# A change to a kernel

A Trainium2 kernel in raw Bass. Each change is traced through the code before it is run; then its result is given, and at the end why.

## The inputs

From the reference program:

~~~python
kernel_name = 'mk_xattn_ffn_d1_seqx_r4_db7af0'
~~~

The reference program's inputs, by name, type and shape:

~~~text
x: float32 [8, 256, 256]
ctx_1024: float32 [8, 77, 256]
itok_BxS_0_1023: int32 [8, 256]
itok_BxS2_0_2047: int32 [8, 77]
L0_xattn_q1_w: float32 [256, 256]
L0_xattn_q2_w: float32 [256, 256]
L0_xattn_kv1_w: float32 [512, 256]
L0_xattn_kv2_w: float32 [512, 256]
L0_xattn_proj_w: float32 [256, 256]
L0_xattn_proj_b: float32 [256]
L0_xattn_norm_w: float32 [256]
L0_xattn_lambda_1: float32 [1, 16, 1, 1]
L0_xattn_lambda_2: float32 [1, 16, 1, 1]
L0_ffn_gate_w: float32 [8, 256]
L0_ffn_gate_up_proj: float32 [8, 2048, 256]
L0_ffn_down_proj: float32 [8, 256, 1024]
~~~

## The kernel

This version passes the check below. Parts that the changes do not touch are left out, as marked.

~~~python
from contextlib import ExitStack
import numpy as np
import concourse.bass as bass
from concourse import mybir
F32 = mybir.dt.float32
BF16 = mybir.dt.bfloat16
F16 = mybir.dt.float16
I32 = mybir.dt.int32
U32 = mybir.dt.uint32
ALU = mybir.AluOpType
ACT = mybir.ActivationFunctionType
AX = mybir.AxisListType
P = 128
B, S, D = 8, 256, 256
SK = 77
H, HD = 16, 16
E, FF = 8, 1024
T = B * S
TT = T // P
TPB = S // P
KC = D // P
FC = FF // P
CAP = 512
SUB = CAP // P
NS = (2 * T + E * (CAP - 1)) // CAP
NTP = NS * SUB
# ... lines 27 to 31 left out
KW = BG * SK
W1N, W2N = KC * 2 * FF, FC * D
EW = 2 * (W1N + W2N)
# ... lines 35 to 38 left out
ATT = [*range(EARLY * NCH), E * NCH - 2, E * NCH - 1]
LATE = [(n, half * CH // 2) for n in range(EARLY * NCH, E * NCH - 2) for half in range(2)]
LSTG = 4
UNITS = (2, 10, 1, 1, 2, 1)
NU = sum(UNITS)
FILL = [FC * s + c for s, chunks in enumerate(((3, 4, 5, 6), (3,), (1, 3, 5, 6, 7), (1, 3, 5, 6, 7), (1, 2, 3, 5, 6, 7), (1, 2, 3, 5, 6, 7))) for c in chunks]
FILL_HI = [k - 1 if k >= 2 * FC and k % FC == 1 else k for k in FILL]
# ... lines 46 to 51 stand in the diff
        def sb(name, shape, dt):
            return ctx.enter_context(nc.sbuf_tensor(name, shape, dt))
        def sem(name):
            return ctx.enter_context(nc.semaphore(name))
        WE = sb("WE", [P, E, EW], BF16)
        FB = sb("FB", [P, 26624 // 2], BF16)
        identf = sb("identf", [P, P], F32)
        ident = identf[:, :].bitcast(BF16).rearrange("p (n two) -> p n two", two=2)[:, :, 1]
        slot_tok = sb("slot_tok", [P, NTP], I32)
        slot_w = sb("slot_w", [P, NTP], F32)
        slot_at = sb("slot_at", [1, 2 * NS], I32)
        def carver(flat, limit):
            at = [0]
            def take(n, dt=F32, parts=P):
                size = n * (2 if dt in (BF16, F16) else 4) // 2
                size += size % 2
                v = flat[0:parts, at[0]:at[0] + size]
                at[0] += size
                assert at[0] <= limit, (at[0], limit)
# ... lines 71 to 77 left out
        qst = [big(H * S, BF16).rearrange("p (h q) -> p h q", h=H) for _ in range(2)]
        kst = [big(H * 2 * SK, BF16).rearrange("p (h n) -> p h n", h=H) for _ in range(2)]
        VWP = H * VW + 16
        vp = big(B * VWP).rearrange("p (b n) -> p b n", b=B)
        wq_sb = big(KC * 2 * D).rearrange("p (k n) -> p k n", k=KC)
        bias_bc = big(D)
# ... lines 84 to 89 left out
        x2 = big(TPB * D).rearrange("p (t n) -> p t n", t=TPB)
        xmid = big(TPB * D).rearrange("p (t n) -> p t n", t=TPB)
        x2s = big(TPB * 2 * D, BF16).rearrange("p (t s n) -> p t s n", t=TPB, s=2)
        ql = big(4 * S, BF16).rearrange("p (m n) -> p m n", m=4)
        pj_sb = big(KC * D).rearrange("p (k n) -> p k n", k=KC)
        ots = big(4 * 512).rearrange("p (g n) -> p g n", g=4)
        xa = big(TPB * D).rearrange("p (t n) -> p t n", t=TPB)
        xd = big(TPB * D).rearrange("p (t n) -> p t n", t=TPB)
        mT = big(S, BF16)
        o_ab = big(TPB * 2 * D).rearrange("p (t a n) -> p t a n", t=TPB, a=2)
# ... lines 100 to 107 left out
        xn = att(TPB * D).rearrange("p (t n) -> p t n", t=TPB)
        xnT = att(KC * S).rearrange("p (k n) -> p k n", k=KC)
        qh = att(4 * S, BF16).rearrange("p (m n) -> p m n", m=4)
        wk_sb = setup(KC * 2 * D).rearrange("p (k n) -> p k n", k=KC)
        wv_sb = setup(KC * D).rearrange("p (k n) -> p k n", k=KC)
        ctx_sb = setup(KC * B * SK).rearrange("p (k n) -> p k n", k=KC)
        kh = [setup(4 * KW, BF16).rearrange("p (m n) -> p m n", m=4) for _ in range(2)]
        kl = [setup(4 * KW, BF16).rearrange("p (m n) -> p m n", m=4) for _ in range(2)]
        after = carver(tail, 2 * W1N)
        oT, x2T, sq_junk = after(KC * P), after(KC * P), after(D)
        split = [after(2 * CH, BF16).rearrange("p (s n) -> p s n", s=2) for _ in range(2)]
# ... lines 119 to 121 left out
        r_pad = after(NTP)
# ... lines 123 to 132 left out
        here = tables(2 * TT * NTP, F16).rearrange("p (g n j) -> p g n j", n=NTP, j=JL)
        rtab = rt(2 * TT * 3 * NTP, F16).rearrange("p (g k n j) -> p g k n j", k=3, n=NTP, j=JL)
# ... lines 135 to 137 left out
        r_oh = [te(rt(TT * E)) for _ in range(2)]
        r_tot, r_inc, r_slot, r_part = (et(rt(TT * E)) for _ in range(4))
# ... lines 140 to 145 left out
        r_m1, r_m2, r_top, r_diff, r_exp = (sm(TT) for _ in range(5))
# ... lines 147 to 149 left out
        r_tile, r_pos = (sm(2 * TT, F16).rearrange("p (g j) -> p g j", j=JL) for _ in range(2))
        r_sli, r_tilei, r_posi = sm(2 * TT, I32), sm(2 * TT, I32), sm(2 * TT, I32)
        r_nt, r_end, r_start, r_base, r_inv, r_size, r_gap, r_last = (rt(E) for _ in range(8))
        r_sizei = rt(E, I32)
        r_tab = rt(2 * NTP).rearrange("p (k n) -> p k n", k=2)
        r_free = rt(NTP)
        r_exf, r_lenf = rt(NS), rt(NS)
        r_past, r_here, r_left = (rt(NS * E).rearrange("p (i e) -> p i e", e=E) for _ in range(3))
        ffb = carver(FB[:, :], 13312)
        xg = [ffb(2 * D, BF16) for _ in range(2)]
        xgT = [ffb(4 * CAP, BF16).rearrange("p (c n) -> p c n", c=4) for _ in range(2)]
# ... lines 161 to 167 stand in the diff
        stage = [FB[:, 3072 + 2 * CH * n:3072 + 2 * CH * (n + 1)].bitcast(F32) for n in range(STG)]
        logits = FB[:, 7168:7168 + 2 * TT * E].bitcast(F32).rearrange("p (t e) -> p t e", t=TT)
        banks = ctx.enter_context(nc.psum_tensor("bank", [P, 8, 512], F32))
        bank = [banks[:, i, :] for i in range(8)]
        sc_bank, st_bank, v_bank, ot_bank = bank[0:2], bank[2:4], bank[4:6], bank[4]
        k_bank = [bank[0:4], [*bank[4:6], *bank[2:4]]]
        A5, A6, A7 = bank[5], bank[6], bank[7]
        up_bank, turn_bank = [bank[0:2], bank[2:4]], bank[7]
        first_bank = bank[6], bank[7], bank[5], bank[0]
        def turned_bank(n):
            return turn_bank if n < 2 * NS - 1 else bank[0]
        def y_bank(s, kc):
            return bank[4 + (KC * s + kc) % 3]
# ... lines 181 to 183 left out
        xs = nc.dram_tensor("x_parts", [T + SUB * P, 2 * D], BF16, kind="Internal").ap()
# ... lines 185 to 266 left out
        sil_ready = sem("sil_ready")
        h_ready = sem("h_ready")
        hi_ready = sem("hi_ready")
        lo_ready = sem("lo_ready")
        d_mm = sem("d_mm")
# ... lines 272 to 277 stand in the diff
        qst_in = [[sem(f"qst_in{p}{half}") for half in range(2)] for p in range(2)]
        xm_out = [sem(f"xm_out{p}") for p in range(2)]
        x2_out = [sem(f"x2_out{p}") for p in range(2)]
        stage_in = [sem(f"stage_in{p}") for p in range(STG)]
        split_out = sem("split_out")
        parked_in = sem("parked_in")
        late_in = [sem(f"late_in{p}") for p in range(LSTG)]
        late_hi = sem("late_hi")
        neg_ready = sem("neg_ready")
        diff_mm = sem("diff_mm")
        diff_ready = sem("diff_ready")
        late_lo = sem("late_lo")
        y_out = [sem(f"y_out{p}") for p in range(2)]
        xg_in = [sem(f"xg_in{p}") for p in range(2)]
        xg_first = [sem(f"xg_first{p}") for p in range(2)]
        block = ctx.enter_context(nc.Block())
        PE_PLAN = (
            ("DT", 0, -1), ("S", 2, 0), ("SC", 2, 1), ("S", 3, 0), ("X2", 0, -2), ("SC", 3, 1), ("S", 4, 0), ("S", 5, 0), ("PV", 0, 0),
            ("OT", 0, -1), ("S", 6, 0), ("S", 7, 0), ("SC", 4, 1), ("SC", 5, 1), ("DT", 1, -1), ("PJ", 0, -1), ("SC", 6, 1), ("S", 8, 0),
            ("S", 9, 0), ("SC", 7, 1), ("PV", 1, 0), ("XT", 0, 3), ("LG", 0, -2), ("SC", 8, 1), ("SC", 9, 1), ("X2", 1, -2), ("S", 10, 0),
            ("S", 11, 0), ("SC", 10, 1), ("Q", 0, 3), ("SC", 11, 1), ("OT", 1, -1), ("S", 12, 0), ("PV", 2, 0), ("S", 13, 0), ("PJ", 1, -1),
# ... lines 299 to 329 left out
        def steps(plan, end=None):
            rest = []
            for b in range(B + 3):
                for kind, i, ahead in plan:
                    if FIRST.get(kind, 0) <= b + ahead < B:
                        if end is None or b < B:
# ... lines 336 to 338 left out
            assert end is None or sorted(rest) == sorted(end)
            for kind, n in end or ():
                yield kind, n % TPB, n // TPB
        def keys_written(engine):
            engine.wait_ge(kd_out[0], 16 * 4)
            engine.wait_ge(kd_again, 16 * 2)
            engine.wait_ge(kd_out[1], 16 * 6)
# ... lines 346 to 357 left out
        def parts(n):
            _, o, apart = piece(ATT[n])
# ... lines 360 to 363 left out
        def late_parts(j):
            n, at = LATE[j]
            _, o, apart = piece(n)
            return [WE[:, n // NCH, x + at:x + at + CH // 2] for x in (o, o + apart)]
        def x2T_of(n):
            return oT if n == TT - 1 else x2T
# ... lines 370 to 376 stand in the diff
                if b > 1:
                    sp.wait_ge(xn_ready, 2 * b if b > 2 else 2)
                sp.dma_start(xd if b == 1 else xa, x[b * S:(b + 1) * S, :].rearrange("(t p) n -> p t n", p=P)).then_inc(x1_in if b == 1 else xa_in, 16)
            load_x(0)
            for k in range(KC):
# ... lines 382 to 398 left out
            def load_late(j):
                n, at = LATE[j]
                if j < LSTG:
                    sp.wait_ge(pv_mm, H * B)
                elif j < LSTG + NU:
# ... lines 404 to 406 left out
                if j == NU:
                    sp.wait_ge(xgt_mm, SUB)
                sp.dma_start(late_stage[j % LSTG], piece(n)[0][:, at:at + CH // 2]).then_inc(late_in[j % LSTG], 16)
            def stack_out(dst, r, parts, a, done):
                rows = dst[a, r * HD:(r + 1) * HD].rearrange("d (j half) n -> j d (half n)", half=2)
                src = parts[:, 2 * a:2 * a + 2, :].rearrange("p m n -> p (m n)")
                sp.dma_start(rows, src).then_inc(done, 16)
            def queries_out(b, a):
                if b >= 2:
                    for half in range(2):
                        sp.wait_ge(qst_in[b % 2][half], 32 * (b // 2))
# ... lines 418 to 423 left out
            def keys_in(b, half):
                heads = slice(half * H // 2, (half + 1) * H // 2)
                if b >= 2:
                    sp.wait_ge(st_mm, H * (b - 2) + (half + 1) * H // 2)
                for a in range(2):
                    n = b % BG * SK
                    sp.dma_start(kst[b % 2][64 * a:64 * a + 3 * HD, heads, a * SK:(a + 1) * SK],
                                 kd[b // BG][a, :, heads, n:n + SK]).then_inc(kst_in[b % 2][half], 16)
            def queries_in(b, half):
                heads = slice(half * H // 2, (half + 1) * H // 2)
                sp.wait_ge(qd_out, 96 * (b + 1))
                for a in range(2):
                    sp.dma_start(qst[b % 2][64 * a:64 * a + QROWS, heads, :], qd[b % 2][a, :, heads, :]).then_inc(qst_in[b % 2][half], 16)
# ... lines 437 to 459 left out
            for half in range(2):
                queries_in(0, half)
# ... lines 462 to 472 left out
            for half in range(2):
                keys_in(1, half)
            for n in range(STG, SPLIT_FIRST + STG):
                load_piece(n)
            for half in range(2):
                queries_in(1, half)
            load_x(3)
            sp.wait_ge(zero_ready, 1)
            for i in range(SUB):
# ... lines 482 to 484 left out
            for kind, i, b in steps(SP_PLAN):
# ... lines 486 to 509 left out
                if kind == "W" and piece_of(b, i) is not None and piece_of(b, i) >= SPLIT_FIRST + STG:
                    load_piece(piece_of(b, i))
            for n in range(EARLY * NCH, len(ATT)):
                park_piece(n)
            def turn_tile(s, i):
                c = SUB * s + i
                sp.wait_ge(xg_in[c % 2], 16 * (c // 2))
# ... lines 517 to 522 stand in the diff
                sp.dma_start(WE[:, E - 1, 2 * W1N:EW], wd).then_inc(parked_in, 16)
            due = [FILL[j - NU - LSTG] if j >= NU + LSTG else 0 for j in range(len(LATE))]
            for j in range(LSTG, NU):
                load_late(j)
            for s in range(NS - 1):
                for half in range(2):
                    if s == E - 2 and half == 1:
# ... lines 530 to 535 stand in the diff
        @block.gpsimd
        def _(pool):
            pool_count = [0]
            def step(ins, n=pool_count):
                ins.then_inc(pool_step, 1)
# ... lines 541 to 546 left out
            def lo_part(n, quarter):
# ... lines 548 to 550 left out
                nc.gpsimd.tensor_tensor(lo[:, c], stage[n % STG][:, c], hi[:, c], ALU.subtract).then_inc(w_lo, 1)
            def routing_constants():
# ... lines 553 to 558 left out
                nc.gpsimd.iota(r_pad.rearrange("p (s i) -> p s i", i=SUB), [[0, NS], [P, SUB]], base=T + 1, channel_multiplier=1, allow_small_or_imprecise_dtypes=True).then_inc(rconst_ready, 1)
# ... lines 560 to 566 left out
            def add_epsilon(w, t, src, src_sem, k, mul, eps, done):
                pool.wait_ge(src_sem, k + 1)
                nc.gpsimd.tensor_scalar(veps[:, w, t:t + 1], src, mul, eps, ALU.mult, ALU.add).then_inc(done, 1)
# ... lines 570 to 596 left out
            for kind, i, b in steps(POOL_PLAN):
# ... lines 598 to 600 left out
                if kind == "RM":
                    add_epsilon(2, i, sumsq[:, i:i + 1], ss_ready, TPB * b + i, 1.0 / D, 1e-6, rms_var)
# ... lines 603 to 606 left out
                if kind == "L" and piece_of(b, i // 4) is not None:
# ... lines 608 to 612 left out
            def gather(c):
                if c in (4, 5):
                    pool.wait_ge(xgt_mm, c - 3)
                if c >= 6:
                    pool.wait_ge(xg_turned[c % 2], 16 * (c // 2 - 2))
                pool.indirect_dma_start(out=gathered(c), out_offset=None, in_=xs,
                                        in_offset=bass.IndirectOffsetOnAxis(ap=slot_tok[:, c:c + 1].bitcast(U32), axis=0),
                                        ).then_inc((xg_first if 2 <= c < 4 else xg_in)[c % 2], 16)
            def scatter(c):
                pool.wait_ge(y_ready, c + 1)
                if c >= SUB and c % SUB == 0:
                    for p in range(2):
                        pool.wait_ge(y_out[p], 8 * c)
                pool.indirect_dma_start(out=out, out_offset=bass.IndirectOffsetOnAxis(ap=slot_tok[:, c:c + 1].bitcast(U32), axis=0),
                                        in_=result_tile(c), in_offset=None, compute_op=ALU.add).then_inc(y_out[c % 2], 16)
            for c in range(SUB + 2):
                gather(c)
            for s in range(NS):
                if s + 1 < NS:
                    gather(SUB * (s + 1) + 2)
                    gather(SUB * (s + 1) + 3)
                if s > 0:
                    scatter(SUB * (s - 1))
                    scatter(SUB * (s - 1) + 1)
                if s + 2 < NS:
                    gather(SUB * (s + 2))
                    gather(SUB * (s + 2) + 1)
                if s > 0:
                    scatter(SUB * (s - 1) + 2)
                    scatter(SUB * (s - 1) + 3)
            for i in range(SUB):
                scatter(SUB * (NS - 1) + i)
            for p in range(2):
                pool.wait_ge(y_out[p], 8 * NTP)
        @block.scalar
        def _(act):
            def hi_part(n):
                act.wait_ge(stage_in[n % STG], 16 * (n // STG + 1))
                if n == EARLY * NCH:
                    act.wait_ge(v_ready, B)
                    keys_written(act)
                nc.scalar.activation(parts(n)[0], stage[n % STG], ACT.Copy).then_inc(w_hi, 1)
            def xnT_copy(b):
# ... lines 656 to 658 left out
                nc.scalar.activation(xnT.rearrange("p k n -> p (k n)"), A6[:, :], ACT.Copy).then_inc(xnT_ready, 1)
            def q_hi(b, a):
# ... lines 661 to 663 left out
                nc.scalar.activation(qh[:, 2 * a:2 * a + 2, :].rearrange("p m n -> p (m n)"), (A6, A7)[a][:, :], ACT.Copy).then_inc(qh_ready, 1)
            def mt_copy(b):
# ... lines 666 to 668 left out
                nc.scalar.activation(mT[0:64, :], A6[0:64, 0:S // 2].bitcast(BF16), ACT.Copy).then_inc(mT_ready, 1)
# ... lines 670 to 675 left out
            def ots_copy(b, g):
# ... lines 677 to 679 left out
                nc.scalar.activation(ots[:, g, :], ot_bank[:, :], ACT.Copy).then_inc(ots_ready, 1)
# ... lines 681 to 685 left out
            def oT_copy(n):
# ... lines 687 to 689 left out
                nc.scalar.activation(oT, bank[bank_no("OT", n)][:, 0:KC * P], ACT.Copy).then_inc(oT_ready, 1)
            def x2_hi(b, i):
# ... lines 692 to 694 left out
                nc.scalar.activation(x2s[:, i, 0, :], x2[:, i, :], ACT.Copy).then_inc(x2h_ready, 1)
            def x2T_copy(n):
# ... lines 697 to 699 left out
                elif n > 0:
                    act.wait_ge(lg_mm, n)
                nc.scalar.activation(x2T_of(n), bank[bank_no("X2", n)][:, 0:KC * P], ACT.Copy).then_inc(x2T_ready, 1)
            def keys_hi(n, m):
                act.wait_ge(kv_mm, 4 * n + m + 1)
                nc.scalar.activation(kh[n][:, m, :], k_bank[n][m][:, 0:KW], ACT.Copy, scale=SCALE).then_inc(kh_ready, 1)
            def values(b):
# ... lines 707 to 710 left out
                nc.scalar.activation(v, v_bank[b % 2][0:SK, 0:D].rearrange("p (h d) -> p h d", h=H), ACT.Copy).then_inc(v_ready, 1)
# ... lines 712 to 718 left out
            for a in range(2):
                rows = slice(64 * a, 64 * a + 2 * HD), slice(64 * a + 2 * HD, 64 * a + 3 * HD)
                for to, r in zip(rows, (2 * HD, HD)):
                    act.dma_start(kst[0][to, :, a * SK:(a + 1) * SK], kd[0][a, 0:r, :, 0:SK]).then_inc(kst_in[0][0], 16)
# ... lines 723 to 745 left out
            def late_hi_part(j):
                act.wait_ge(late_in[j % LSTG], 16 * (j // LSTG + 1))
                nc.scalar.activation(late_parts(j)[0], late_stage[j % LSTG], ACT.Copy).then_inc(late_hi, 1)
            def difference(j):
                act.wait_ge(diff_mm, j + 1)
                nc.scalar.activation(late_parts(j)[1], bank[(3, 4)[j % 2]][:, :], ACT.Copy).then_inc(diff_ready, 1)
            keys_written(act)
            for kind, i, b in steps(ACT_PLAN, ACT_END):
# ... lines 754 to 772 left out
                if kind == "H" and piece_of(b, i) is not None:
                    hi_part(piece_of(b, i))
            def xgT_copy(i):
                act.wait_ge(xgt_mm, i + 1)
                nc.scalar.activation(xgT[0][:, :, i * P:(i + 1) * P], first_bank[i][:, 0:2 * P].bitcast(BF16).rearrange("p (c n) -> p c n", c=4),
                                     ACT.Copy).then_inc(xgT_by_act, 1)
# ... lines 779 to 790 left out
            nc.scalar.activation(sq_junk[:, 0:1], sq_junk[:, 1:2], ACT.Silu)
            def silu(k):
                act.wait_ge(g_mm, k + 1)
                if k >= 2:
                    act.wait_ge(lo_ready, k - 1)
# ... lines 796 to 809 stand in the diff
                    k = FC * s + c
                    if k > 0:
# ... lines 812 to 818 stand in the diff
            yT_copy(NS - 1, 0)
        @block.vector
        def _(dve):
            count = [0]
            def step(ins):
                count[0] += 1
                ins.then_inc(dve_step, 1)
# ... lines 826 to 835 left out
            def ln1_norm(b):
                for t in range(TPB):
# ... lines 838 to 840 left out
                    nc.vector.tensor_scalar(xn[:, t, :], x_of(b)[:, t, :], mv[:, 0, t, 0:1], rstd[:, 0, t:t + 1],
                                            ALU.subtract, ALU.mult).then_inc(xn_ready, 1)
# ... lines 843 to 848 left out
            def keys_lo(n, m):
                dve.wait_ge(kh_ready, 4 * n + m + 1)
                nc.vector.scalar_tensor_tensor(out=kl[n][:, m, :], in0=k_bank[n][m][:, 0:KW], scalar=SCALE, in1=kh[n][:, m, :],
                                               op0=ALU.mult, op1=ALU.subtract).then_inc(kl_ready, 1)
# ... lines 853 to 862 left out
            def q_lo(b, a):
                dve.wait_ge(qh_ready, 2 * b + a + 1)
                m = slice(2 * a, 2 * a + 2)
                nc.vector.tensor_tensor(ql[:, m, :].rearrange("p m n -> p (m n)"), (A6, A7)[a][:, :], qh[:, m, :].rearrange("p m n -> p (m n)"),
                                        ALU.subtract).then_inc(ql_ready, 1)
# ... lines 868 to 873 left out
            def negate(b):
# ... lines 875 to 879 left out
                step(nc.vector.tensor_scalar(hi, src, -1.0, None, ALU.mult))
                nc.vector.scalar_tensor_tensor(out=lo, in0=src, scalar=-1.0, in1=hi,
                                               op0=ALU.mult, op1=ALU.subtract).then_inc(mneg_ready, 1)
# ... lines 883 to 899 left out
            for k in range(KC):
                nc.vector.tensor_scalar(pj_sb[:, k, :], pj_sb[:, k, :], normw[:, k:k + 1], None, ALU.mult).then_inc(pj_ready, 1)
# ... lines 902 to 905 left out
            for kind, i, b in steps(DVE_PLAN, DVE_END):
# ... lines 907 to 917 left out
                if kind == "DV":
                    if n == 0:
                        dve.wait_ge(pads_out, 32 * SUB)
# ... lines 921 to 929 left out
                    nc.vector.tensor_tensor(o_sb[:, i, :], o_ab[:, i, 0, :], o_ab[:, i, 1, :], ALU.add).then_inc(o_ready, 1)
                if kind == "P1":
# ... lines 932 to 936 left out
                    nc.vector.scalar_tensor_tensor(out=xmid[:, i, :], in0=bank[bank_no("PJ", n)][:, 0:D], scalar=rstd[:, 2, i:i + 1], in1=xd[:, i, :],
                                                   op0=ALU.mult, op1=ALU.add).then_inc(xm1_ready, 1)
                if kind == "P2":
                    dve.wait_ge(xm1_ready, n + 1)
                    nc.vector.tensor_tensor(xmid[:, i, :], xmid[:, i, :], bias_bc, ALU.add).then_inc(xm_ready, 1)
# ... lines 942 to 944 left out
                if kind == "N2":
# ... lines 946 to 949 left out
                    nc.vector.tensor_scalar(x2[:, i, :], xmid[:, i, :], mv[:, 1, i, 0:1], rstd[:, 1, i:i + 1],
                                            ALU.subtract, ALU.mult).then_inc(x2_ready, 1)
                if kind == "XL":
                    dve.wait_ge(x2h_ready, n + 1)
                    nc.vector.tensor_tensor(x2s[:, i, 1, :], x2[:, i, :], x2s[:, i, 0, :], ALU.subtract).then_inc(x2l_ready, 1)
                if kind == "LC":
                    if n == TT - 5:
                        keys_written(dve)
                        dve.wait_ge(v_ready, B)
                        nc.vector.tensor_scalar(nident, identf[:, :], -1.0, None, ALU.mult).then_inc(neg_ready, 1)
# ... lines 960 to 971 left out
            for c, m in ((0, r_m1), (1, r_m2)):
                step(nc.vector.tensor_reduce(m, prev, AX.X, ALU.max))
                if c == 1:
                    nc.vector.tensor_tensor(r_diff, r_m2, r_m1, ALU.subtract).then_inc(route_d, 1)
# ... lines 976 to 982 left out
            nc.vector.tensor_tensor(r_mask.rearrange("p e t -> p t e"), r_oh[0], r_oh[1], ALU.add).then_inc(route_m, 1)
# ... lines 984 to 1000 left out
            step(nc.vector.tensor_scalar(r_fits, r_fits, float(NS - E), None, ALU.is_le))
            step(nc.vector.tensor_tensor(r_extra, r_extra, bc(r_fits, E), ALU.mult))
            step(nc.vector.tensor_reduce(r_nt, r_extra.rearrange("p j e -> p e j"), AX.X, ALU.max))
            step(nc.vector.tensor_scalar(r_nt, r_nt, 1.0, None, ALU.add))
            step(nc.vector.tensor_tensor_scan(r_end, r_one8, r_nt, 0.0, ALU.mult, ALU.add))
            step(nc.vector.reciprocal(r_inv, r_nt))
            step(nc.vector.tensor_tensor(r_inv, r_inc[:, :, TT - 1], r_inv, ALU.mult))
            step(nc.vector.tensor_scalar(r_sizei, r_inv, 1.0, float(CAP), ALU.add, ALU.min))
            step(nc.vector.tensor_copy(r_size, r_sizei))
            step(nc.vector.reciprocal(r_inv, r_size))
            step(nc.vector.tensor_tensor(r_start, r_end, r_nt, ALU.subtract))
            step(nc.vector.tensor_scalar(r_base, r_start, float(CAP), None, ALU.mult))
            step(nc.vector.tensor_scalar(r_gap, r_size, -1.0, float(CAP), ALU.mult, ALU.add))
            step(nc.vector.scalar_tensor_tensor(out=r_part, in0=r_slot, scalar=0.25, in1=bc(r_inv, TT), op0=ALU.add, op1=ALU.mult))
            step(nc.vector.tensor_scalar(r_parti, r_part, -0.5, None, ALU.add))
            step(nc.vector.tensor_tensor(r_part, r_parti, bc(r_gap, TT), ALU.mult))
            step(nc.vector.tensor_tensor(r_slot, r_slot, bc(r_base, TT), ALU.add))
            step(nc.vector.tensor_tensor(r_slot, r_slot, r_part, ALU.add))
            for c in range(2):
                step(nc.vector.tensor_tensor(r_key, r_oh[c], r_slot.rearrange("p e t -> p t e"), ALU.mult))
                step(nc.vector.tensor_reduce(r_sl[:, c * TT:(c + 1) * TT], r_key, AX.X, ALU.add))
# ... lines 1022 to 1028 left out
            for q in range(RG):
# ... lines 1030 to 1033 left out
                step(nc.vector.tensor_tensor(here[:, g], r_cols[:, 0:NTP, :].unsqueeze(1).broadcast_to([P, G, NTP, JL]), spread(r_tile, NTP), ALU.is_equal))
                nc.vector.tensor_tensor(oneh[:, g], r_cols.unsqueeze(1).broadcast_to([P, G, P, JL]), spread(r_pos, P), ALU.is_equal).then_inc(route_t, 1)
                nc.vector.tensor_tensor(rtab[:, g, 0], here[:, g], spread(r_toks, NTP), ALU.mult).then_inc(route_t, 1)
            dve.wait_ge(route_mm, 2)
            toks = bank[2][:, 0:NTP]
            step(nc.vector.scalar_tensor_tensor(out=r_free, in0=toks, scalar=0.0, in1=r_pad, op0=ALU.is_equal, op1=ALU.mult))
            nc.vector.scalar_tensor_tensor(out=slot_tok[:, :], in0=toks, scalar=-1.0, in1=r_free, op0=ALU.add, op1=ALU.add).then_inc(idx_ready, 1)
            for q in range(RG):
                g = slice(q * G, (q + 1) * G)
                for k, v in ((1, halves(r_wh)), (2, halves(r_wl))):
                    nc.vector.tensor_tensor(rtab[:, g, k], here[:, g], spread(v, NTP), ALU.mult).then_inc(route_w, 1)
            every = lambda v: v.unsqueeze(1).broadcast_to([P, NS, E])
            slot_no = bc(r_iota[:, 0:NS], E)
            step(nc.vector.tensor_tensor(r_past, slot_no, every(r_end), ALU.is_ge))
            step(nc.vector.tensor_reduce(r_exf, r_past, AX.X, ALU.add))
            step(nc.vector.tensor_scalar(slot_at[:, 0:NS], r_exf[0:1, :], float(E - 1), float(EW), ALU.min, ALU.mult))
            step(nc.vector.tensor_tensor(r_here, slot_no, every(r_start), ALU.is_ge))
            step(nc.vector.tensor_tensor(r_here, r_here, r_past, ALU.subtract))
            step(nc.vector.tensor_tensor(r_last, r_start, r_size, ALU.mult))
            step(nc.vector.tensor_tensor(r_last, r_last, r_inc[:, :, TT - 1], ALU.add))
            step(nc.vector.tensor_tensor(r_left, slot_no, every(r_size), ALU.mult))
            step(nc.vector.tensor_tensor(r_left, every(r_last), r_left, ALU.subtract))
            step(nc.vector.tensor_tensor(r_left, r_left, every(r_size), ALU.min))
            step(nc.vector.tensor_tensor(r_left, r_left, r_here, ALU.mult))
            step(nc.vector.tensor_reduce(r_lenf, r_left, AX.X, ALU.add))
            nc.vector.tensor_scalar(slot_at[:, NS:2 * NS], r_lenf[0:1, :], 1.0, float(CAP), ALU.max, ALU.min).then_inc(slots_ready, 1)
            dve.wait_ge(route_mm, 3)
            step(nc.vector.tensor_copy(r_tab.rearrange("p k n -> p (k n)"), bank[1][:, 0:2 * NTP]))
            nc.vector.tensor_tensor(slot_w[:, :], r_tab[:, 0, :], r_tab[:, 1, :], ALU.add).then_inc(w_ready, 1)
            for i in (1, 3):
                dve.wait_ge(xgt_mm, i + 1)
                nc.vector.tensor_copy(xgT[0][:, :, i * P:(i + 1) * P],
                                      first_bank[i][:, 0:2 * P].bitcast(BF16).rearrange("p (c n) -> p c n", c=4)).then_inc(xgT_by_dve, 1)
            def hidden(k):
                dve.wait_ge(sil_ready, k + 1)
# ... lines 1069 to 1088 stand in the diff
                dve.wait_ge(late_hi, j + 1)
                hi, lo = late_parts(j)
                nc.vector.tensor_tensor(lo, late_stage[j % LSTG], hi, ALU.subtract).then_inc(late_lo, 1)
            for s in range(NS):
                for c in range(FC):
                    k = FC * s + c
# ... lines 1095 to 1103 stand in the diff
                    if s == NS - 1 and c == 4:
                        result(SUB * (s - 1) + 1)
                    if k in FILL:
                        late_lo_part(NU + FILL.index(k))
            hidden_lo(FC * NS - 1)
            yT_copy(NS - 1)
            for c in range(LAST, NTP):
                result(c)
        @block.tensor
        def _(pe):
# ... lines 1114 to 1120 left out
            def transposed_x(b):
                pe.wait_ge(xn_ready, TPB * (b + 1))
                A = bank_for(6, xnT_ready, b + 1)
                for k in range(KC):
                    for t in range(TPB):
                        ins = nc.tensor.transpose(A[:, k * S + t * P:k * S + (t + 1) * P], xn[:, t, k * P:(k + 1) * P], identf[:, :])
                ins.then_inc(xt_mm, 1)
            def queries(b, a):
                pe.wait_ge(wq_in, 16 * KC)
                pe.wait_ge(xnT_ready, b + 1)
                A = bank_for(6 + a, ql_ready, 2 * b + a + 1)
                for half in range(2):
                    m = 2 * a + half
                    for k in range(KC):
                        ins = nc.tensor.matmul(A[:, half * S:(half + 1) * S], wq_sb[:, k, m * P:(m + 1) * P], xnT[:, k, :],
                                               start=(k == 0), stop=(k == KC - 1))
                ins.then_inc(q_mm, 1)
            def scores_for_max(b, g):
# ... lines 1139 to 1148 left out
                for n, h in enumerate(heads):
                    ins = nc.tensor.matmul(sc_bank[g % 2][:, 2 * SK * n:2 * SK * (n + 1)], qst[b % 2][:, h, t * P:(t + 1) * P], kst[b % 2][:, h, :],
                                           start=True, stop=True)
                ins.then_inc(sc_mm, 1)
            def transposed_max(b):
                pe.wait_ge(mneg_ready, b + 1)
                A = bank_for(6, mT_ready, b + 1)
                for t in range(TPB):
                    ins = nc.tensor.transpose(A[0:64, t * 64:(t + 1) * 64].bitcast(BF16), mneg[:, t].rearrange("p a s h -> p (a s h)"), ident[:, :])
                ins.then_inc(mt_mm, 1)
            def scores(b, h):
# ... lines 1160 to 1165 left out
                for a in range(2):
                    ins = nc.tensor.matmul(st_bank[h % 2][0:SK, a * S:(a + 1) * S], kst[b % 2][:, h, a * SK:(a + 1) * SK], qst[b % 2][:, h, :],
                                           start=True, stop=True)
                ins.then_inc(st_mm, 1)
# ... lines 1170 to 1181 left out
            def heads_to_tokens(n, i):
                pe.wait_ge(ots_ready, 4 * (n // TPB) + 4)
                for a in range(2):
                    A = bank_for((2 if n == TT - 1 else 5) + a, o_ready, n + 1)
                    for g in range(4):
                        c = a * S + i * P
                        ins = nc.tensor.transpose(A[:, g * P:(g + 1) * P], ots[:, g, c:c + P], identf[:, :])
                ins.then_inc(dt_mm, 1)
            def turned(src, src_sem, n, done, bank_no, taken_by):
                pe.wait_ge(src_sem, n + 1)
                A = bank_for(bank_no, taken_by, n + 1)
                for k in range(KC):
                    ins = nc.tensor.transpose(A[:, k * P:(k + 1) * P], src[:, k * P:(k + 1) * P], identf[:, :])
                ins.then_inc(done, 1)
            def product(src, src_sem, n, weights, width, done, bank_no, taken_by):
                pe.wait_ge(src_sem, n + 1)
                A = bank_for(bank_no, taken_by, n + 1)
                for k in range(KC):
                    ins = nc.tensor.matmul(A[:, 0:width], src[:, k * P:(k + 1) * P], weights[:, k, :], start=(k == 0), stop=(k == KC - 1))
                ins.then_inc(done, 1)
# ... lines 1202 to 1205 left out
            def keys(n):
                for m in range(4):
                    if n == 1 and m >= 2:
                        pe.wait_ge(kl_ready, m + 1)
                    for k in range(KC):
                        ins = nc.tensor.matmul(k_bank[n][m][:, 0:KW], wk_sb[:, k, m * P:(m + 1) * P], ctx_sb[:, k, n * KW:(n + 1) * KW],
                                               start=(k == 0), stop=(k == KC - 1))
                    ins.then_inc(kv_mm, 1)
            def values(b):
# ... lines 1215 to 1220 left out
                for k in range(KC):
                    ins = nc.tensor.matmul(v_bank[b % 2][0:SK, 0:D], ctx_sb[:, k, b * SK:(b + 1) * SK], wv_sb[:, k, :],
                                           start=(k == 0), stop=(k == KC - 1))
                ins.then_inc(v_mm, 1)
# ... lines 1225 to 1262 left out
            def differences(n):
                for j in range(unit[0], unit[0] + n):
# ... lines 1265 to 1272 left out
                    to = bank[(3, 4)[j % 2]][:, :]
                    nc.tensor.matmul(to, identf[:, :], late_stage[j % LSTG], start=True, stop=False)
                    nc.tensor.matmul(to, nident, late_parts(j)[0], start=False, stop=True).then_inc(diff_mm, 1)
# ... lines 1276 to 1308 left out
            for j in range(2 * TT):
# ... lines 1310 to 1314 left out
                ins = nc.tensor.matmul(bank[2][:, 0:NTP], oneh[:, g, :, o], rtab[:, g, 0, :, o], start=(j == 0), stop=(j == 2 * TT - 1))
            ins.then_inc(route_mm, 1)
            differences(UNITS[3])
            for j in range(2 * TT):
# ... lines 1319 to 1321 left out
                ins = nc.tensor.matmul(bank[1][:, 0:2 * NTP], oneh[:, g, :, o], rtab[:, g, 1:3, :, o].rearrange("p k n -> p (k n)"),
                                       start=(j == 0), stop=(j == 2 * TT - 1))
            ins.then_inc(route_mm, 1)
            wf = WE[:, :, :].rearrange("p e n -> p (e n)")
            long = [nc.tensor.shape_register(n) for n in range(2)]
            def turned_rows(i):
                pe.wait_ge((xg_in if i < 2 else xg_first)[i % 2], 16)
                A = first_bank[i][:, 0:2 * P].bitcast(BF16)
                for c in range(4):
                    ins = nc.tensor.transpose(A[:, c * P:(c + 1) * P], gathered(i)[:, c * P:(c + 1) * P], ident[:, :])
                ins.then_inc(xgt_mm, 1)
            clamped = "the vector engine bounds the table by min and max before it stores it"
            def slot_table():
                _, v = nc.values_load_multi_w_load_instructions(slot_at[0:1, :], engines=[pe.engine], min_val=0, max_val=(E - 1) * EW,
                                                                skip_runtime_bounds_check_because=clamped)
                return v[0:NS], [nc.s_assert_within(n, 1, CAP, skip_runtime_bounds_check_because=clamped) for n in v[NS:2 * NS]]
            def set_length(s):
                pe.move_shape([long[s % 2]], [[(1, length[s])]])
            def up(s, c, at):
                k = FC * s + c
# ... lines 1342 to 1356 left out
                terms = [(kc, wpart, part) for kc in range(KC) for wpart, part in ((0, 0), (0, 1), (1, 0))]
                for gu in range(2):
                    to = up_bank[k % 2][gu][:, :].shape_from_register(long[s % 2])
                    for z, (kc, wpart, part) in enumerate(terms):
                        o = wpart * W1N + kc * 2 * FF + gu * FF + c * P
                        ins = nc.tensor.matmul(to, wf[:, bass.ds(at + o, P)], xgT[s % 2][:, 2 * part + kc, :].shape_from_register(long[s % 2]),
                                               start=(z == 0), stop=(z == len(terms) - 1))
                ins.then_inc(g_mm, 1)
            def down(s, c, at):
                k = FC * s + c
                pe.wait_ge(lo_ready, k + 1)
                for kc in range(KC):
                    before = KC * s + kc - 3
                    if c == 0 and before >= 0:
                        pe.wait_ge(yT_ready[before % KC], before // KC + 1)
                    to = y_bank(s, kc)[:, :].shape_from_register(long[s % 2])
                    for wpart, part in ((0, 0), (0, 1), (1, 0)):
# ... lines 1374 to 1380 stand in the diff
                for kc in range(KC):
                    pe.wait_ge(yT_ready[kc], s + 1)
                if 0 < 2 * s + half < 2 * NS - 1:
                    pe.wait_ge(y_ready, 2 * (2 * s + half))
                for i in range(2):
                    r = (2 * half + i) * P
                    for kc in range(KC):
                        ins = nc.tensor.transpose(turned_bank(2 * s + half)[:, i * D + kc * P:i * D + (kc + 1) * P], yT[:, kc, r:r + P], identf[:, :])
                ins.then_inc(yt_mm, 1)
# ... lines 1390 to 1395 left out
            at, length = slot_table()
# ... lines 1397 to 1399 left out
            pe.wait_ge(w_lo, 4 * EARLY * NCH)
            for s in range(NS):
                for c in range(FC):
                    up(s, c, at[s])
                    if c >= 2:
# ... lines 1405 to 1413 stand in the diff
            down(NS - 1, FC - 2, at[NS - 1])
            down(NS - 1, FC - 1, at[NS - 1])
            turned_result(NS - 1, 0)
            turned_result(NS - 1, 1)
_SHAPES = {"x": (T, D), "ctxT": (D, B * SK), "wqT": (D, 2 * D), "wkT": (D, 2 * D), "wvT": (D, D), "projT": (D, D),
           "proj_b": (D,), "norm_w": (D, 1), "lam1": (H,), "lam2": (H,), "gateT": (D, E), "w1": (E, P, W1N), "w2": (E, P, W2N)}
def kernel(**inputs):
# ... lines 1421 to 1425 left out
    def by_half(w1, w2):
        return np.stack([w1, w2]).reshape(2, H // 2, 2, HD, D).transpose(4, 0, 2, 1, 3).reshape(D, 2 * D)
    arrays = {
        "x": a["x"].reshape(T, D),
        "ctxT": a["ctx_1024"].reshape(B * SK, D).T,
        "wqT": by_half(a["L0_xattn_q1_w"], a["L0_xattn_q2_w"]),
        "wkT": by_half(kv1[:D], kv2[:D]),
        "wvT": kv1[D:].T,
        "projT": a["L0_xattn_proj_w"].T,
        "proj_b": a["L0_xattn_proj_b"],
        "norm_w": a["L0_xattn_norm_w"].reshape(D, 1),
# ... lines 1437 to 1440 left out
        "w2": a["L0_ffn_down_proj"].transpose(0, 2, 1).reshape(E, FC, P, D).transpose(0, 2, 1, 3).reshape(E, P, W2N),
# ... lines 1442 to 1444 left out
    out = nc.dram_tensor("out", (T + SUB * P, D), F32, kind="ExternalOutput").ap()
    moe_attention_kernel(nc, *args, out)
    r = _run(nc, [{k: cont(v) for k, v in arrays.items()}], core_ids=[0])
    return r.results[0]["out"][:T].reshape(B, S, D)
~~~

## The check

Each version is built for the chip and then run in the instruction-level simulator with its race detector on. The run must end, and the outputs must be finite and agree with the reference within bounds. A version can fail by a data race, a semaphore race, a deadlock, NaN or inf, wrong values, a read of memory that it has not written, or a refusal by the build. The simulator fills memory that was never written with NaN and refuses most reads of bytes that still belong to an earlier tile.

## Change 1, to the kernel above

~~~diff
--- before.py
+++ after.py
@@ -46,6 +46,7 @@
 JL = 4
 LAST = NTP - SUB
 RG = 4
+BY_DMA = range(6, NS - 2)
 def moe_attention_kernel(nc, x, ctxT, wqT, wkT, wvT, projT, proj_b, norm_w, lam1, lam2, gateT, w1, w2, out):
     ctx = ExitStack()
     with ctx:
@@ -161,7 +162,8 @@
         hid = [ffb(CAP) for _ in range(2)]
         hT = [ffb(2 * CAP, BF16).rearrange("p (s n) -> p s n", s=2) for _ in range(3)]
         yT = ffb(KC * CAP).rearrange("p (k n) -> p k n", k=KC)
-        y_sb = [ffb(D) for _ in range(2)]
+        y_parts = yT.rearrange("p k n -> p (k n)").bitcast(BF16).rearrange("p (i k f) -> p i k f", i=SUB, k=2 * KC)
+        y_sb = [ffb(D) for _ in range(2)] + [hT[2].rearrange("p s n -> p (s n)")[:, 2 * D * i:2 * D * (i + 1)].bitcast(F32) for i in range(2)]
         spare = carver(FB[:, 7680:13312], 5632)
         pr = [tail[:, 2 * W1N + 1024 * n:2 * W1N + 1024 * (n + 1)].bitcast(F32) for n in range(4)] + [spare(512) for _ in range(4)]
         late_stage = [tail[:, 2 * W1N + CH * n:2 * W1N + CH * (n + 1)].bitcast(F32) for n in range(LSTG)]
@@ -272,6 +274,9 @@
         yT_ready = [sem(f"yT{kc}_ready") for kc in range(KC)]
         yt_mm = sem("yt_mm")
         y_ready = sem("y_ready")
+        yh_ready = sem("yh_ready")
+        y_turned = [sem(f"y_turned{i}") for i in range(SUB)]
+        yw_ready = sem("yw_ready")
         dve_step = sem("dve_step")
         pool_step = sem("pool_step")
         kst_in = [[sem(f"kst_in{p}{half}") for half in range(2)] for p in range(2)]
@@ -370,7 +375,19 @@
         def gathered(c):
             return y_sb[c % 2].bitcast(BF16) if 2 <= c < 4 else xg[c % 2]
         def result_tile(c):
-            return xg[c % 2].bitcast(F32) if LAST <= c < LAST + 2 else y_sb[c % 2]
+            return xg[c % 2].bitcast(F32) if LAST <= c < LAST + 2 else y_sb[c % (SUB if c >= SUB * BY_DMA[0] else 2)]
+        def h_buffer(k):
+            return k % 3 if k < FC * BY_DMA[0] else k % 2
+        def h_before(k):
+            return next((j for j in range(k - 1, -1, -1) if h_buffer(j) == h_buffer(k)), None)
+        def turned_by_pe(s):
+            return 2 * (s - sum(n < s for n in BY_DMA))
+        def y_parts_free(engine, s):
+            if s - 1 in BY_DMA:
+                for i in range(SUB):
+                    engine.wait_ge(y_turned[i], 16 * (BY_DMA.index(s - 1) + 1))
+            elif s > 0:
+                engine.wait_ge(yt_mm, turned_by_pe(s))
         @block.sync
         def _(sp):
             def load_x(b):
@@ -517,6 +534,12 @@
                 if s >= 2:
                     sp.wait_ge(g_mm, FC * (s - 1))
                 sp.dma_start(xgT[s % 2][:, :, i * P:(i + 1) * P], xg[c % 2].rearrange("p (k f) -> p k f", k=4), transpose=True).then_inc(xg_turned[c % 2], 16)
+            def turn_result(s, i):
+                c = SUB * s + i
+                for kc in range(KC):
+                    sp.wait_ge(yT_ready[kc], s + 1)
+                sp.wait_ge(y_out[c % 2], 16 * (c // 2 - (s > BY_DMA[0])))
+                sp.dma_start(y_sb[i].bitcast(BF16).rearrange("p (k f) -> p k f", k=2 * KC), y_parts[:, i], transpose=True).then_inc(y_turned[i], 16)
             def park_in():
                 sp.wait_ge(split_out, 64)
                 sp.wait_ge(late_lo, len(LATE) - NU)
@@ -530,6 +553,9 @@
                         park_in()
                     for i in range(2):
                         turn_tile(s + 1, 2 * half + i)
+                    if s - 1 in BY_DMA:
+                        for i in range(2):
+                            turn_result(s - 1, 2 * half + i)
                     for j in range(NU, len(LATE)):
                         if FC * s + (0, 3)[half] <= due[j] < FC * s + (3, FC)[half]:
                             load_late(j)
@@ -796,14 +822,22 @@
                 nc.scalar.activation(hid[k % 2], up_bank[k % 2][0][:, :], ACT.Silu).then_inc(sil_ready, 1)
             def hidden_hi(k):
                 act.wait_ge(h_ready, k + 1)
-                if k >= 3:
-                    act.wait_ge(d_mm, k - 2)
-                nc.scalar.activation(hT[k % 3][:, 0, :], hid[k % 2], ACT.Copy).then_inc(hi_ready, 1)
+                if h_before(k) is not None:
+                    act.wait_ge(d_mm, h_before(k) + 1)
+                nc.scalar.activation(hT[h_buffer(k)][:, 0, :], hid[k % 2], ACT.Copy).then_inc(hi_ready, 1)
             def yT_copy(s, kc):
                 act.wait_ge(d_mm, FC * (s + 1))
-                if s > 0:
-                    act.wait_ge(yt_mm, 2 * s)
+                y_parts_free(act, s)
                 nc.scalar.activation(yT[:, kc, :], y_bank(s, kc)[:, :], ACT.Copy).then_inc(yT_ready[kc], 1)
+            def result_hi(s, kc):
+                act.wait_ge(d_mm, FC * (s + 1))
+                y_parts_free(act, s)
+                nc.scalar.activation(y_parts[:, :, kc, :], y_bank(s, kc).rearrange("p (i f) -> p i f", i=SUB), ACT.Copy).then_inc(yh_ready, 1)
+            def weighted_hi(c):
+                act.wait_ge(y_turned[c % SUB], 16 * (BY_DMA.index(c // SUB) + 1))
+                act.wait_ge(y_ready, c - 1)
+                nc.scalar.activation(turn_bank[:, c % 2 * D:(c % 2 + 1) * D], y_sb[c % SUB].bitcast(BF16)[:, 0:D], ACT.Copy,
+                                     scale=slot_w[:, c:c + 1]).then_inc(yw_ready, 1)
             act.wait_ge(idx_ready, 1)
             for s in range(NS):
                 for c in range(FC):
@@ -812,7 +846,14 @@
                         hidden_hi(k - 1)
                     silu(k)
                     if c in (1, 2) and s > 0:
-                        yT_copy(s - 1, c - 1)
+                        if s - 1 in BY_DMA:
+                            result_hi(s - 1, c - 1)
+                        else:
+                            yT_copy(s - 1, c - 1)
+                    if c in (5, 6, 7) and s - 1 in BY_DMA:
+                        weighted_hi(SUB * (s - 1) + c - 5)
+                    if c == 0 and s - 2 in BY_DMA:
+                        weighted_hi(SUB * (s - 1) - 1)
                     if k in FILL_HI:
                         late_hi_part(NU + FILL_HI.index(k))
             hidden_hi(FC * NS - 1)
@@ -1069,20 +1110,28 @@
                 nc.vector.tensor_tensor(hid[k % 2], hid[k % 2], up_bank[k % 2][1][:, :], ALU.mult).then_inc(h_ready, 1)
             def hidden_lo(k):
                 dve.wait_ge(hi_ready, k + 1)
-                nc.vector.tensor_tensor(hT[k % 3][:, 1, :], hid[k % 2], hT[k % 3][:, 0, :], ALU.subtract).then_inc(lo_ready, 1)
+                nc.vector.tensor_tensor(hT[h_buffer(k)][:, 1, :], hid[k % 2], hT[h_buffer(k)][:, 0, :], ALU.subtract).then_inc(lo_ready, 1)
             def yT_copy(s):
                 dve.wait_ge(d_mm, FC * (s + 1))
                 if s > 0:
                     dve.wait_ge(yt_mm, 2 * s)
                 nc.vector.tensor_copy(yT[:, 1, :], y_bank(s, 1)[:, :]).then_inc(yT_ready[1], 1)
+            def result_lo(s, kc):
+                dve.wait_ge(yh_ready, KC * BY_DMA.index(s) + kc + 1)
+                nc.vector.tensor_tensor(y_parts[:, :, KC + kc, :], y_bank(s, kc).rearrange("p (i f) -> p i f", i=SUB), y_parts[:, :, kc, :], ALU.subtract).then_inc(yT_ready[kc], 1)
             def result(c):
-                dve.wait_ge(yt_mm, c // 2 + 1)
+                if c // SUB in BY_DMA:
+                    dve.wait_ge(yw_ready, c - SUB * BY_DMA[0] + 1)
+                    nc.vector.scalar_tensor_tensor(out=y_sb[c % SUB], in0=y_sb[c % SUB].bitcast(BF16)[:, D:2 * D], scalar=slot_w[:, c:c + 1],
+                                                   in1=turn_bank[:, c % 2 * D:(c % 2 + 1) * D], op0=ALU.mult, op1=ALU.add).then_inc(y_ready, 1)
+                    return
+                dve.wait_ge(yt_mm, turned_by_pe(c // SUB) + c % SUB // 2 + 1)
                 if LAST <= c < LAST + 2:
                     dve.wait_ge(xg_turned[c % 2], 32 * (NS - 1))
                 elif c >= LAST + 2:
                     dve.wait_ge(y_out[c % 2], 16 * (c // 2 - 1))
                 elif c >= 2:
-                    dve.wait_ge(y_out[c % 2], 16 * (c // 2))
+                    dve.wait_ge(y_out[c % 2], 16 * (c // 2 - (c // SUB > BY_DMA[0])))
                 turned = turned_bank(c // 2)[:, c % 2 * D:(c % 2 + 1) * D]
                 nc.vector.tensor_scalar(result_tile(c), turned, slot_w[:, c:c + 1], None, ALU.mult).then_inc(y_ready, 1)
             def late_lo_part(j):
@@ -1095,9 +1144,17 @@
                     if k > 0:
                         hidden_lo(k - 1)
                     hidden(k)
-                    if c in (4, 5, 7) and 0 < s < NS - 1:
+                    if s - 1 in BY_DMA:
+                        if c in (2, 3):
+                            result_lo(s - 1, c - 2)
+                        if c in (6, 7):
+                            result(SUB * (s - 1) + c - 6)
+                    elif c in (4, 5, 7) and 0 < s < NS - 1:
                         result(SUB * (s - 1) + (4, 5, 7).index(c))
-                    if c == 0 and s > 1:
+                    if s - 2 in BY_DMA:
+                        if c < 2:
+                            result(SUB * (s - 2) + 2 + c)
+                    elif c == 0 and s > 1:
                         result(SUB * (s - 1) - 1)
                     if s == NS - 1 and c in (4, 6, 7):
                         result(SUB * (s - 1) + (4, 0, 6, 7).index(c))
@@ -1374,7 +1431,7 @@
                         o = 2 * W1N + wpart * W2N + c * D + kc * P
                         first = c == 0 and wpart == 0 and part == 0
                         last = c == FC - 1 and wpart == 1
-                        ins = nc.tensor.matmul(to, wf[:, bass.ds(at + o, P)], hT[k % 3][:, part, :].shape_from_register(long[s % 2]),
+                        ins = nc.tensor.matmul(to, wf[:, bass.ds(at + o, P)], hT[h_buffer(k)][:, part, :].shape_from_register(long[s % 2]),
                                                start=first, stop=last, skip_group_check=True)
                 ins.then_inc(d_mm, 1)
             def turned_result(s, half):
@@ -1405,9 +1462,9 @@
                         down(s, c - 2, at[s])
                     elif s > 0:
                         down(s - 1, FC - 2 + c, at[s - 1])
-                    if c == 3 and s > 0:
+                    if c == 3 and s > 0 and s - 1 not in BY_DMA:
                         turned_result(s - 1, 0)
-                    if c == (6 if s < NS - 1 else 5) and s > 0:
+                    if c == (6 if s < NS - 1 else 5) and s > 0 and s - 1 not in BY_DMA:
                         turned_result(s - 1, 1)
                     if c == 3 and s + 1 < NS:
                         set_length(s + 1)
~~~

### Trace

1. The diff, hunk by hunk.
 - `BY_DMA = range(6, NS - 2)`.
 - `y_parts`, a bf16 view of `yT`; `y_sb` gains two tiles laid in `hT[2]`.
 - New semaphores `yh_ready`, `y_turned[0..3]`, `yw_ready`.
 - `result_tile` index; helpers `h_buffer`, `h_before`, `turned_by_pe`, `y_parts_free`.
 - sync: `turn_result`, a transposing DMA from `y_parts` to `y_sb`, issued per half when `s - 1 in BY_DMA`.
 - ACT: `hidden_hi` buffers and wait, `yT_copy` wait, new `result_hi` and `weighted_hi` (writes bank 7), loop placement.
 - DVE: `hidden_lo`, new `result_lo`, `result` branches, loop placement.
 - PE: `down` buffer index; `turned_result` skipped for `s - 1 in BY_DMA`.

2. Constants. NS = (4096 + 8·511)//512 = 15, SUB = 4, NTP = 60, LAST = 56, FC = 8, KC = 2. `BY_DMA` is 6..12, seven slots.

3. Does moving `hT` to two buffers break a reader? `h_before(47)` = 44, `h_before(48)` = 45, `h_before(49)` = 46, `h_before(50)` = 48. Each waits `d_mm >= h_before + 1`, so the last reader of that buffer is done. `hT[2]` is last used at k = 47 (slot 5). Its new user `turn_result(6, 2)` waits `yT_ready` at 7, which follows `d_mm >= 56`. Closed.

4. Shapes. `yT` holds 1024 fp32 = 2048 bf16 = 4·4·128. `hT[2]` holds 1024 bf16, and the two tiles take 512 each. The transpose has the form of `turn_tile`: out[f, k, p] = in[p, k, f]. Here p is the feature and f the token, so `y_sb[i]` gets hi in columns 0:256 and lo in 256:512. It is 2-byte, into SBUF, from the same sync stream as the other transposes, so the one-stream rule holds. Closed.

5. Is the in-place `result` safe? It writes bytes 4j..4j+3 and reads 512+2j. At j = 254 it writes up to 1019 and the next read is at 1022; at j = 255 read and write belong to one element. It has two tensor inputs, and the Trainium skill's VectorE page gives 2x_2P only to a single source. The hi half was read by `weighted_hi` before `yw_ready`. Closed.

6. Order of results on DVE. Slot 7: c=0 gives `result(23)`; c=6,7 give 24, 25. Slot 8: c=0,1 give 26, 27. Slot 13 gives 48, 49 at c=6,7; slot 14 gives 50, 51 at c=0,1, then 52 and 53 at c=4, 54 at c=6 and 55 at c=7. `y_ready` counts in order.

7. Can the early DMA slots stall? `turn_result(6, 0)` waits `y_out[0] >= 192`: the scatters of 0..22, twelve of them. `turn_result(6, 2)` waits 16·13, so scatter 24 must land. It follows `result(24)` at slot 7 c=6, which needs `weighted_hi(24)` at ACT c=5; ACT first waits for tile 2 at c=7. Before scatter 24 the pool issues gathers 34 and 35, which need tiles 32 and 33 turned; sync issues those in slot 7's first half. No cycle.

8. Bank 7. `weighted_hi(c)` writes half `c % 2` after `y_ready >= c - 1`, so its own half is free. Is the other half's reader ordered? `weighted_hi(25)` waits `y_ready >= 24`, which is met by `result(23)`; `result(24)` reads the other 256 columns and only needs `yw_ready >= 1`. Nothing printed orders them, and the Trainium skill's PSUM page calls two engines on one bank and quadrant a collision even at disjoint columns. The overlap depends on timing: ACT writes right after `silu(54)`, while DVE first runs `hidden(54)`. A possible fault.

9. Now the `yt_mm` counts. Increments come from `turned_result`, one per call. PE calls it in the loop for s-1 = 0..5 and 13 only: 7·2 = 14. After the loop come `turned_result(14, 0)` and `(14, 1)`, giving 16 in total; the old code gave 28 before these and 30 at the end.
 - `turned_by_pe(6)` = 12: ACT's `result_hi(6, ·)` is met by slots 0..5.
 - `turned_by_pe(13)` = 12: `result(52)` waits 13, the first call of slot 13. Met.
 - `turned_by_pe(14)` = 14: ACT's `yT_copy(14, 0)` is met.
 - `result(56)` waits 15 and `result(58)` waits 16, consistent.

10. Is every `yt_mm` waiter converted? The DVE copy stands as context, unchanged: `if s > 0: dve.wait_ge(yt_mm, 2 * s)`. Its call after the loop is `yT_copy(NS - 1)`, that is `yt_mm >= 28`. At that point the count is 14. The two remaining increments are in `turned_result(14, half)`, which first waits `pe.wait_ge(yT_ready[kc], s + 1)` for kc = 0 and 1. `yT_ready[1] >= 15` needs exactly this DVE copy, since ACT's tail runs only `yT_copy(NS - 1, 0)`. Even with both calls the total is 16, below 28.

11. Could `yT_ready[1]` reach 15 otherwise? Slots 0..5 give 6 from ACT, slots 6..12 give 7 from `result_lo`, and slot 13 gives 1 from ACT: 14. The fifteenth is the blocked one. DVE, PE, then the pool at scatter 56 all stop.

12. Weighing. The bank 7 overlap of step 8 depends on the schedule and on how the detector treats disjoint columns. The wait of step 10 is unreachable on every schedule, since `yt_mm` cannot pass 14 before it. The forecast is a hang at the last slot: DVE waits for 28, PE waits for `yT_ready[1]`.

Verdict before the run: it deadlocks (chance of passing: 3 in 100).

### Result

The version failed with a data race.

~~~text
PsumBankConflict: PSUM bank conflict (core 0): DVE READ(bank) and the earlier Activation WRITE(bank) both use PSUM bank 7, partitions 0-31, and nothing orders them: the earlier instruction is Activation instruction #510 and engine DVE is only synchronized with Activation instructions through #509.
Prior Instruction I-3184 : ACT Activation wait:S[y_ready]>=24 out=[dt.float32@bank_set+3840:[[4096, 128], [1, 256]]] in=[dt.bfloat16@FB_set+12800:[[13312, 128], [1, 256]], 0, dt.float32@slot_w_set+25:[[60, 128], [1, 1]], 0] func=ActivationFunctionType.Copy  update:S[yw_ready]++1
Current Instruction I-5107 : DVE TensorScalarPtr wait:S[yw_ready]>=1 out=[dt.float32@FB_set+6144:[[6656, 128], [1, 256]]] in=[dt.bfloat16@FB_set+12544:[[13312, 128], [1, 256]], dt.float32@slot_w_set+24:[[60, 128], [1, 1]], dt.float32@bank_set+3584:[[4096, 128], [1, 256]]] op0=AluOpType.mult reverse0=False op1=AluOpType.add reverse1=False apply_transpose=False is_tensor_scalar_addr=False is_scalar_tensor_tensor=True is_tensor_tensor_scan=False negate_second_output=False  update:S[y_ready]++1
~~~

## Trying a fix

Step 8 found this: `result(24)` (I-5107) reads bank 7 after `yw_ready` >= 1, unordered against `weighted_hi(25)` (I-3184), which waits only for `y_ready` >= 24. The write must wait for c results. Step 10's `yt_mm` >= 28 and `turn_result`'s `y_out` count, one short, need mending too.

~~~diff
--- before.py
+++ after.py
@@ -539,5 +539,5 @@
                 for kc in range(KC):
                     sp.wait_ge(yT_ready[kc], s + 1)
-                sp.wait_ge(y_out[c % 2], 16 * (c // 2 - (s > BY_DMA[0])))
+                sp.wait_ge(y_out[c % 2], 16 * (c // 2))
                 sp.dma_start(y_sb[i].bitcast(BF16).rearrange("p (k f) -> p k f", k=2 * KC), y_parts[:, i], transpose=True).then_inc(y_turned[i], 16)
             def park_in():
@@ -836,5 +836,5 @@
             def weighted_hi(c):
                 act.wait_ge(y_turned[c % SUB], 16 * (BY_DMA.index(c // SUB) + 1))
-                act.wait_ge(y_ready, c - 1)
+                act.wait_ge(y_ready, c)
                 nc.scalar.activation(turn_bank[:, c % 2 * D:(c % 2 + 1) * D], y_sb[c % SUB].bitcast(BF16)[:, 0:D], ACT.Copy,
                                      scale=slot_w[:, c:c + 1]).then_inc(yw_ready, 1)
@@ -1114,6 +1114,5 @@
             def yT_copy(s):
                 dve.wait_ge(d_mm, FC * (s + 1))
-                if s > 0:
-                    dve.wait_ge(yt_mm, 2 * s)
+                y_parts_free(dve, s)
                 nc.vector.tensor_copy(yT[:, 1, :], y_bank(s, 1)[:, :]).then_inc(yT_ready[1], 1)
             def result_lo(s, kc):
~~~

`result(c - 1)` now precedes each `weighted_hi(c)` write; it runs after `hidden` of a chunk whose `silu` ACT has issued, so no cycle. The last DVE copy waits for 14, which `yt_mm` reaches. Without the full `y_out` count, `turn_result(8, 0)` could count scatter 30's increments for scatter 28's; the longer wait needs only scatters whose results precede it. The left-out PE and sync lines remain a risk. Chance of passing: 80 in 100.

The patched version passed the check.

The pass shows `weighted_hi` ordered behind every earlier bank 7 read, a cure; it was not run on a chip. The counts 14 and `16 * (c // 2)` were not tested one by one, so the run proves neither alone. After slot 6 the longer `y_out` wait also covers the other tile of the same parity, whose bytes the transpose does not overwrite; a semaphore per tile would count that tile's own scatter alone.

## Why change 1 failed

The rule is the PSUM page's: two engines on one bank and quadrant need an order, even at disjoint columns. Before the change bank 7's writer here was PE, and `turned_result` waits for `y_ready` at `2 * (2 * s + half)`, all earlier results, whichever half they read.

A run on the chip can go wrong too: where such accesses overlap, the page reports `PSUM_COLLISION` (status 1004). Whether they overlap depends on timing.

The trace in hindsight. Step 8 found the exact pair. Step 12 went wrong in ranking it below the hang because the overlap "depends on the schedule". What is missing is an order, and that holds on every schedule. The pair also occurs in slot 7, while the blocked wait comes after the slot 14 loop. Step 8's chunk numbers were off: slot 7 at c = 6 is k = 62, so the calls are `silu(62)` and `hidden(62)`, not 54.

The hang of steps 10 and 11 is sound by count: 28 wanted, 14 reached. It was not run, because the race came first. The patched version lacks it: `y_parts_free(dve, s)` asks for 14.

Step 7 read `y_out` counts as whole scatters. That holds for the slot 6 waits it checked: `scatter(24)` itself waits for 192, and 26 comes only after `turn_result(6, 2)` has seen 208. It was not checked for later slots. In the failing version nothing printed makes scatter 30 wait for 28, which shares `y_out[0]`, so 240 at `turn_result(8, 0)` can be met by parts of both. An uncounted increment is safe if it is ordered after the wait or after the counted increments, and here it is neither (not run). In the patched version `turn_result(7, 2)` waits for 240, so 30 follows 28.

To carry over. When a change puts two engines on one PSUM bank in the same partition quadrant, check that something orders each pair of their accesses, reads included, even where the columns are disjoint. Here the writer has to wait for the latest read of either half, not only of its own half. Rank a missing order found early in the program above a hang that comes later.
